# A change to a kernel

A Trainium2 kernel in raw Bass. Each change is traced through the code before it is run; then its result is given, and at the end why.

## The inputs

From the reference program:

~~~python
kernel_name = 'mk_prb_d1_jaxref_r8_18a394'
~~~

The reference program's inputs, by name, type and shape:

~~~text
L0_attn_x: float32 [8, 512, 128]
L0_attn_c_attn_w: float32 [384, 128]
L0_attn_c_attn_b: float32 [384]
L0_attn_q2l_w: float32 [32, 8]
L0_attn_q2l_b: float32 [32]
L0_attn_kv2l_w: float32 [32, 8]
L0_attn_kv2l_b: float32 [32]
L0_attn_l2o_w: float32 [8, 32]
L0_attn_l2o_b: float32 [8]
L0_attn_wqk_w: float32 [32, 32]
L0_attn_wqk_b: float32 [32]
L0_attn_cproj_w: float32 [128, 128]
L0_attn_cproj_b: float32 [128]
L0_ffn_router_w: float32 [7, 128]
L0_ffn_routing_bias: float32 [7]
L0_ffn_sw1: float32 [352, 128]
L0_ffn_sw2: float32 [128, 352]
L0_ffn_sw3: float32 [352, 128]
L0_ffn_ew1: float32 [7, 352, 128]
L0_ffn_ew2: float32 [7, 128, 352]
L0_ffn_ew3: float32 [7, 352, 128]
~~~

## The kernel

This version passes the check below. Parts that the changes do not touch are left out, as marked.

~~~python
import numpy as np
import concourse.bass as bass
from concourse import mybir
from contextlib import ExitStack
F32 = mybir.dt.float32
F32R = mybir.dt.float32r
BF16 = mybir.dt.bfloat16
I32 = mybir.dt.int32
U32 = mybir.dt.uint32
ALU = mybir.AluOpType
ACT = mybir.ActivationFunctionType
AX = mybir.AxisListType
B, T, C = 8, 512, 128
H = 16
HD = C // H
L = 32
I = 352
E = 7
P = 128
N = B * T
NT = N // P
HG = P // L
G_PER_PAIR = H // HG
PAIRS = B // 2
PT = 2 * T
QT = T // P
STEPS = PAIRS * H
GROUPS = STEPS // HG
SLOTS = 5
SBANKS = 3
KROWS = 3 * L
SROWS = KROWS + 2
VW = HD + 1
# ... lines 34 to 36 left out
IC = [P, P, I - 2 * P]
TC = 512
TT = TC // P
CHUNKS = N // TC
CW = C + 2
YRING = 4
ETILES = NT + E - 1
ETABLE = ETILES + 2
MASKED = -3.0e38
SCALE = float(L) ** -0.5
FIRST, LAST = -3, STEPS + 4
# ... lines 48 to 50 left out
TENSOR_ORDER = ('SSTSTTTSSTSTSTST', 'SSSTTTSTSTTSSSTT')
# ... lines 52 to 60 left out
XW = ETABLE // XL
KH, KL, QH, QL = range(4)
# ... lines 63 to 65 left out
    at, out = 0, {}
# ... lines 67 to 74 left out
LATE, LATE_W = columns(cosr=T, sinr=T, mask=T, wqk=P, wqk_b=1, lat_b=4)
# ... lines 76 to 78 left out
        part = np.asarray(parts[name], np.float32)
        out[:, where] = part.reshape(P, -1)
    return out
def key_tile(b, slot):
    return slot if b == 0 else QT - 1 - slot
# ... lines 84 to 91 left out
    mask = np.zeros((P, T), np.float32)
# ... lines 93 to 101 left out
        "cosr": np.tile(cos, (HG, 1)).astype(np.float32),
        "sinr": np.tile(sin * sign, (HG, 1)).astype(np.float32),
# ... lines 104 to 109 left out
def build(nc, d, out):
    ctx = ExitStack()
    with ctx:
        def keep(name, shape, dt):
            return ctx.enter_context(nc.sbuf_tensor(name, shape, dt))
        def sem(name):
            return ctx.enter_context(nc.semaphore(name))
        def under(*parts):
            with ExitStack() as below:
                return [below.enter_context(nc.sbuf_tensor(*part)) for part in parts]
        bank = [ctx.enter_context(nc.psum_tensor(f"bank{i}", [P, 512], F32)) for i in range(8)]
        latent = nc.dram_tensor("latent", [2, 2, C, N], F32, kind="Internal").ap()
        sorted_x = nc.dram_tensor("sorted_x", [ETABLE * P, CW], F32, kind="Internal").ap()
        early = keep("early", [P, EARLY_W], F32)
        tile_expert = keep("tile_expert", [P, ETABLE], I32)
        const_row = keep("const_row", [P, C], F32)
        w13H, = under(("w13H", [C, E, 2 * I], F32R))
        dkq = keep("dkq", [P, 4, 2, PT], F32R)
        attn_stack = ExitStack()
        with attn_stack:
            def sb(name, shape, dt):
                return attn_stack.enter_context(nc.sbuf_tensor(name, shape, dt))
            late = sb("late", [P, LATE_W], F32)
            wout = sb("wout", [C, C], F32)
            wl2 = sb("wl2", [KROWS, 4, P], F32R)
            v_all = sb("v_all", [P, NT, VB, VW], F32)
            w13, w2 = under(("w13", [C, E, 2 * I], F32), ("w2", [P, E, 3, C], F32))
# ... lines 137 to 156 stand in the diff
        rstd = sb("rstd", [P, NT], F32)
        shift = sb("shift", [P, NT], F32)
        fold = sb("fold", [P, FOLD_W], F32)
        shared = sb("shared", [P, SHARED_W], F32)
        wl2_raw = sb("wl2_raw", [KROWS, 4, P], F32)
# ... lines 162 to 174 left out
        hT = sb("hT", [P, 2, 3, TC], F32)
# ... lines 176 to 187 left out
        before, cnt, nt_e, end_e, off_e = (sb(name, [P, E], F32) for name in ("before", "cnt", "nt_e", "end_e",
                                                                             "off_e"))
        tot = pr
        tk1, tk2, tq1, tq2 = (dkq[:, kind, 1, :].bitcast(F32) for kind in range(4))
# ... lines 192 to 203 left out
        cosr, sinr, wqk = late[:, LATE["cosr"]], late[:, LATE["sinr"]], late[:, LATE["wqk"]]
        wqk_b, lat_b = late[:, LATE["wqk_b"]], late[:, LATE["lat_b"]]
# ... lines 206 to 219 left out
        wl_high, wl_low = sem("wl_high"), sem("wl_low")
        xc_high, xc_low = sem("xc_high"), sem("xc_low")
        qk_ready, qk_high, qk_low = sem("qk_ready"), sem("qk_high"), sem("qk_low")
        latent_out, stk_set = sem("latent_out"), [sem(f"stk_set{G}") for G in range(3)]
        fb_ready, fb_used = sem("fb_ready"), sem("fb_used")
        k0_added, k0_high, k0_low = sem("k0_added"), sem("k0_high"), sem("k0_low")
        q0_added, q0_ready, q0_high, q0_full, q0_low = (sem("q0_added"), sem("q0_ready"), sem("q0_high"),
                                                        sem("q0_full"), sem("q0_low"))
# ... lines 228 to 232 left out
        row_sorted = sem("row_sorted")
        VG = 3
# ... lines 235 to 242 stand in the diff
            @block.sync
# ... lines 244 to 250 stand in the diff
                sp.dma_start(wl2_raw[:], d["wl2"]).then_inc(wl2_in, 16)
                sp.dma_start(late[:], d["late"]).then_inc(late_in, 16)
                sp.wait_ge(pad_in, 16)
                for i in range(ETABLE // 4):
                    sp.dma_start(sorted_x[4 * P * i:4 * P * (i + 1), :].rearrange("(p a) c -> p a c", p=P),
                                 pad[:]).then_inc(pad_out, 16)
                def store_base(c):
# ... lines 258 to 278 stand in the diff
                            sp.dma_start(stk[L * r:L * (r + 1), 0, :, :].bitcast(F32),
                                         latent[hl, :, 2 * L:3 * L, 0:PT].rearrange("k i n -> i k n")
# ... lines 281 to 286 stand in the diff
                for G in range(3):
                    sp.wait_ge(stk_set[G], 48)
            @block.gpsimd
            def _(pool):
                nc.gpsimd.memset(v_all[:, :, :, HD], 1.0).then_inc(v_clear, 1)
                for s in range(CHUNKS):
# ... lines 293 to 301 left out
                def scatter(count):
                    for _ in range(count):
                        t = next(tiles)
                        pool.indirect_dma_start(sorted_x, bass.IndirectOffsetOnAxis(pos[:, t:t + 1], 0), xn[:, t, :],
                                                None).then_inc(row_sorted, 16)
                def add_halves(t1, t2, f, used, added):
                    half = slice(T * f, T * (f + 1))
                    pool.wait_ge(fb_used, used)
                    nc.gpsimd.tensor_tensor(t1[:, half], t1[:, half], t2[:, half], ALU.add).then_inc(added, 1)
                def low_half(kind, full, high, f, ready, low):
                    half = slice(T * f, T * (f + 1))
                    pool.wait_ge(ready, f + 1)
                    nc.gpsimd.tensor_tensor(dkq[:, kind, 0, half], full[:, half], dkq[:, high, 0, half].bitcast(F32),
                                            ALU.subtract).then_inc(low, 1)
                tiles = iter(range(NT))
                pool.wait_ge(pos_ready, 1)
# ... lines 318 to 336 stand in the diff
            @block.scalar
            def _(act):
                act.dma_start(early[:], d["early"]).then_inc(early_in, 16)
                def root(s):
                    act.wait_ge(var_ready, s + 1)
                    cols = slice(TT * s, TT * (s + 1))
# ... lines 343 to 424 left out
            def _(pe):
# ... lines 426 to 451 left out
                def fold_bias():
                    pe.wait_ge(m1_copied, 1)
                    for g in range(G_PER_PAIR):
                        last = nc.tensor.matmul(FB[:, C:C + 1], oproj[:, g, :], kvb, start=(g == 0),
                                                stop=(g == G_PER_PAIR - 1), skip_group_check=True)
                    last.then_inc(o_ready, 1)
                def fold_out():
                    pe.wait_ge(o_spread, 2)
                    nc.tensor.matmul(FB[:, 2 * C:3 * C], m1T[:], cprojT, start=True, stop=True,
                                     skip_group_check=True).then_inc(wout_ready, 1)
                def fold_const():
                    pe.wait_ge(wout_copied, 1)
                    nc.tensor.matmul(FB[:, 3 * C:4 * C], o_rep[:], cprojT, start=True, stop=False,
# ... lines 465 to 471 stand in the diff
                    if s:
                        values(s - 1)
                    if s in FOLDS:
                        FOLDS[s]()
# ... lines 476 to 479 left out
                def latents(c):
                    for k in range(2):
                        if c:
                            pe.wait_ge(qk_low, 2 * (c - 1) + k + 1)
                        split_product(QB[k][:], wq1H[:, k, :], wq1L[:, k, :], xcH[:, c % 2, :], xcL[:, c % 2, :]
                                      ).then_inc(qk_ready, 1)
# ... lines 486 to 489 left out
                def shared_hidden(c, k):
                    u = 3 * c + k
                    if u >= 2:
                        pe.wait_ge(sh_gate, u - 1)
                    for half in range(2):
                        cols = slice(half * I + P * k, half * I + P * k + IC[k])
                        last = split_product(HB[2 * (u % 2) + half][0:IC[k], :], w13sH[:, cols], w13sL[:, cols],
                                             xcH[:, c % 2, :], xcL[:, c % 2, :])
                    last.then_inc(sh_ready, 1)
                def project(c, place):
                    if (c, place) not in PROJECT:
                        return
                    n = PROJECT[c, place]
                    k, f, ab = PIECES[n]
                    if n == 0:
                        pe.wait_ge(stk_set[0], 48)
                        pe.wait_ge(wl_low, 1)
                        pe.wait_ge(pos_ready, 1)
                    else:
# ... lines 509 to 514 stand in the diff
                    if f:
                        pe.wait_ge(q0_full, f)
# ... lines 517 to 527 stand in the diff
                def prefix():
# ... lines 529 to 533 left out
                                     start=True, stop=True, skip_group_check=True).then_inc(prefix_ready, 1)
# ... lines 535 to 543 stand in the diff
                    shared_hidden(c, 0)
# ... lines 545 to 559 stand in the diff
                def norm_stats(s):
                    i = s
                    dve.wait_ge(x_in[i], 16)
                    for t in range(TT * i, TT * (i + 1)):
                        last = nc.vector.bn_stats(stats[:, t, :], x[:, i, t % TT, :])
                    last.then_inc(stats_ready, 1)
                    dve.wait_ge(stats_ready, s + 1)
                    for t in range(TT * i, TT * (i + 1)):
                        last = nc.vector.bn_aggr(mv[:, t, :], stats[:, t, :])
                    last.then_inc(mean_ready, 1)
# ... lines 570 to 579 left out
                def fold_heads():
                    dve.wait_ge(m1_ready, 1)
                    nc.vector.tensor_copy(m1T[:], FB[:, 0:C]).then_inc(m1_copied, 1)
                def fold_bias():
                    dve.wait_ge(o_ready, 1)
                    nc.vector.tensor_tensor(o_col[:], FB[:, C:C + 1], out_b, ALU.add).then_inc(o_spread, 1)
                    dve.wait_ge(o_spread, 1)
                    nc.vector.tensor_scalar(o_rep[:], ones, o_col[:, 0:1], None, ALU.mult).then_inc(o_spread, 1)
                def fold_out():
                    dve.wait_ge(wout_ready, 1)
                    nc.vector.tensor_copy(wout[:], FB[:, 2 * C:3 * C]).then_inc(wout_copied, 1)
                def fold_const():
# ... lines 592 to 598 stand in the diff
                for s in range(1, CHUNKS):
                    if s + 1 < CHUNKS:
                        norm_stats(s + 1)
                    inverse(s)
                    if s in FOLDS:
                        FOLDS[s]()
                dve.wait_ge(wq_high, 1)
# ... lines 606 to 614 stand in the diff
                    ins.then_inc(routed, 1)
                    dve.wait_ge(routed, chained[0])
                def clip_logits():
                    dve.wait_ge(v_copied, len(VGROUPS))
                    chain(nc.vector.tensor_tensor(lg[:], v_all[:, :, H, 0:E].rearrange("p t e -> p e t"),
                                                  router_b.unsqueeze(2).to_broadcast([P, E, NT]), ALU.add))
# ... lines 621 to 718 left out
                def shared_gate(c, k):
                    u = 3 * c + k
                    dve.wait_ge(sh_silu, u + 1)
                    if c >= 2:
                        dve.wait_ge(so_ready, c - 1)
                    nc.vector.tensor_tensor(hT[0:IC[k], c % 2, k, :], h1[0:IC[k], u % 2, :],
                                            HB[2 * (u % 2) + 1][0:IC[k], :], ALU.mult).then_inc(sh_gate, 1)
                def rope(c, place):
                    if (c, place) not in PROJECT:
                        return
                    n = PROJECT[c, place]
                    k, f, ab = PIECES[n]
                    half = slice(T * f, T * (f + 1))
                    if n == 0:
                        dve.wait_ge(late_in, 16)
                    dve.wait_ge(fb_ready, n + 1)
                    nc.vector.scalar_tensor_tensor(((tq1, tq2), (tk1, tk2))[k][ab][:, half], FB[:],
                                                   lat_b[:, 2 * k + ab:2 * k + ab + 1], (cosr, sinr)[ab],
                                                   ALU.add, ALU.mult).then_inc(fb_used, 1)
                def shared_add(c):
# ... lines 739 to 750 stand in the diff
                    latent_low(c)
# ... lines 752 to 759 stand in the diff
                    rope(c, 2)
# ... lines 761 to 773 stand in the diff
    yn = sb("yn", [P, 2, 2 * QT, C], F32)
    yT = sb("yT", [C, QT * P], F32)
    xres = sb("xres", [P, 2 * QT, C], F32)
    scratch = sb("scratch", [P, 2, T], BF16)
    mx = sb("mx", [P, 2, 2 * QT], F32)
# ... lines 779 to 791 left out
    cosr, sinr, mask = late[:, LATE["cosr"]], late[:, LATE["sinr"]], late[:, LATE["mask"]]
    wqk, wqk_b, lat_b = late[:, LATE["wqk"]], late[:, LATE["wqk_b"]], late[:, LATE["lat_b"]]
    S = bank[0:SBANKS]
# ... lines 795 to 808 stand in the diff
    st_ready, exp_done, cut_done, pv_done = sem("st_ready"), sem("exp_done"), sem("cut_done"), sem("pv_done")
# ... lines 810 to 821 left out
    XT, YE, GT = bank[4], bank[5], bank[6:8]
# ... lines 823 to 835 left out
        pair, part = (n - 20) // H, (n - 20) % H
# ... lines 837 to 845 left out
    with nc.Block() as block:
        @block.sync
        def _(sp):
            def fill(m):
                g, h, slot = m // HG, m % HG, m % SLOTS
                if h == 0 and g:
                    sp.wait_ge(kl_ready, 2 * g)
                    sp.wait_ge(qh_ready, 2 * g)
                    sp.wait_ge(ql_ready, 2 * g)
                if m >= SLOTS:
                    sp.wait_ge(st_ready, 8 * (m - SLOTS) + 8)
                rows = slice(L * h, L * (h + 1))
                for r, parts in enumerate((slice(KH, QH + 1, 2), slice(KH, QL + 1, 3), slice(KL, QH + 1))):
                    sp.dma_start(KQ[L * r:L * (r + 1), :, slot, :].bitcast(F32),
# ... lines 860 to 866 stand in the diff
                    sp.wait_ge(mxT_copied, m + 1)
                    for hl in range(2):
                        sp.dma_start(KQ[KROWS + hl:KROWS + hl + 1, 1, m % SLOTS, :].bitcast(F32),
                                     mxT[:, m % 2, hl, :].bitcast(F32)).then_inc(mx_in[m % 2], 16)
# ... lines 871 to 873 left out
            for half in range(2):
                sp.wait_ge(o_added, 2 * (PAIRS - 1) + half + 1)
# ... lines 876 to 879 left out
        def _(pool):
# ... lines 881 to 884 left out
            def add_q(G, f):
                half = slice(T * f, T * (f + 1))
                pool.wait_ge(pa_used, 8 * (G - 1) + 4 + 2 * f + 2)
                nc.gpsimd.tensor_tensor(tq1[:, half], tq1[:, half], tq2[:, half], ALU.add).then_inc(q_added, 1)
# ... lines 889 to 893 left out
            def low_q(G, f):
                half = slice(T * f, T * (f + 1))
                pool.wait_ge(qf_ready, 2 * (G - 1) + f + 1)
                nc.gpsimd.tensor_tensor(dkq[:, QL, G % 2, half], tq2[:, half], dkq[:, QH, G % 2, half].bitcast(F32),
                                        ALU.subtract).then_inc(ql_ready, 1)
            WORK = {(0, 0): (add_q, 1, 1),
# ... lines 900 to 904 left out
                    (3, -1): (add_q, 0, 0),
# ... lines 906 to 918 stand in the diff
                for slot in range(QT):
                    if 0 <= n < STEPS:
                        pool.wait_ge(exp_done, 8 * n + 2 * slot + 2)
                        step = min(PW[slot], PCOLS - PW[slot])
                        diag = prob[:, n % 4, slot, 0:2 * step].rearrange("p (b k) -> p b k", b=2)[:, :, 0:P]
# ... lines 924 to 938 left out
        def _(act):
            def high_k(G, f):
                half = slice(T * f, T * (f + 1))
                act.wait_ge(k_added, 2 * (G - 1) + f + 1)
                if G >= 2 and f == 0:
                    for m in range(HG * (G - 2), HG * (G - 1)):
                        act.wait_ge(filled[m % SLOTS], 48 * (m // SLOTS + 1))
                nc.scalar.copy(dkq[:, KH, G % 2, half], tk1[:, half]).then_inc(kh_ready, 1)
            def load_latents(G, r):
                pair, g = G // G_PER_PAIR, G % G_PER_PAIR
                if r == 0:
                    act.wait_ge(pa_ready, 8 * (G - 2))
                act.dma_start(stk[L * r:L * (r + 1), G % 2, :, :].bitcast(F32),
                             latent[(0, 0, 1)[r], :, L * g:L * (g + 1), PT * pair:PT * (pair + 1)
                                    ].rearrange("k i n -> i k n")).then_inc(stk_in[G % 2], 16)
# ... lines 954 to 959 left out
            def high_q(G, f):
                half = slice(T * f, T * (f + 1))
                act.wait_ge(wq_ready, 2 * (G - 1) + f + 1)
                nc.scalar.activation(dkq[:, QH, G % 2, half], M[:], ACT.Identity, bias=wqk_b).then_inc(qh_ready, 1)
            def full_q(G, f):
                half = slice(T * f, T * (f + 1))
                nc.scalar.activation(tq2[:, half], M[:], ACT.Identity, bias=wqk_b).then_inc(qf_ready, 1)
# ... lines 967 to 982 left out
            def load_w13(es):
                if es.start == 0:
                    act.wait_ge(pa_ready, 8 * GROUPS - 8)
                    act.wait_ge(kl_ready, 2 * GROUPS - 2)
                    act.wait_ge(wq_ready, 2 * GROUPS - 2)
# ... lines 988 to 1003 stand in the diff
                    load_latents(G + 1, part)
                if n in ROWS_AT:
                    load_rows(ROWS_AT[n])
                if n in W13_AT:
                    load_w13(slice(*W13_AT[n]))
# ... lines 1009 to 1071 left out
        def _(pe):
# ... lines 1073 to 1078 left out
            def value_round(pair, j, first, final):
# ... lines 1080 to 1087 left out
                for b in range(2):
                    cell, at = prob_at(b, j)
                    for hp in range(2):
                        q = 2 * b + hp
                        last = nc.tensor.matmul(Y[L * q:L * q + VW, c0:T],
# ... lines 1093 to 1095 left out
                if final:
                    last.then_inc(pv_done, 1)
            def project(G, part, ab):
                f = part % 2
                kd = 2 - 2 * (part // 2) + ab
# ... lines 1101 to 1111 stand in the diff
                nc.tensor.matmul(out_, wH, aL, start=False, stop=False)
                return nc.tensor.matmul(out_, wL, aH, start=False, stop=True)
            def x_transpose(t):
                if t % XW == 0:
                    pe.wait_ge(xs_in[t // XW], 16)
                if t == 0:
                    pe.wait_ge(exp_done, 8 * STEPS)
# ... lines 1119 to 1158 left out
            def scores(m, i):
                b = i % 2
                q = QT - 1 - key_tile(b, i // 2)
                w = max(P * (q + 1), 2 * P)
                k = 8 * m + i
                if i == 0:
                    pe.wait_ge(filled[m % SLOTS], 48 * (m // SLOTS + 1))
                if k >= SBANKS:
                    pe.wait_ge(s_max, k - SBANKS + 1)
                nc.tensor.matmul(S[k % SBANKS][:, 0:w], KQ[0:KROWS, 1, m % SLOTS, T * b + P * q:T * b + P * (q + 1)],
                                 KQ[0:KROWS, 0, m % SLOTS, T * b:T * b + w], start=True, stop=True).then_inc(s_ready, 1)
            def scores_by_key(n, i):
# ... lines 1171 to 1180 left out
                nc.tensor.matmul(ST[b][:, 0:T - q0], KQ[0:SROWS, 0, n % SLOTS, T * b + P * j:T * b + P * (j + 1)],
                                 KQ[0:SROWS, 1, n % SLOTS, T * b + q0:T * (b + 1)], start=True, stop=True
                                 ).then_inc(st_ready, 1)
            def latent_scores(G, f):
                pe.wait_ge(q_added, 2 * (G - 1) + f + 1)
# ... lines 1186 to 1194 stand in the diff
                if n == STEPS:
                    x_transpose(0)
                if n == STEPS + 2:
                    x_transpose(1)
                    hidden(0)
                kinds = TENSOR_ORDER[n % 2]
                for at in range(len(kinds) + 1):
                    m = n + 1
                    if at == MAX_T_AT[n % 2] and 0 <= m < STEPS:
                        pe.wait_ge(s_max, 8 * m + 8)
# ... lines 1205 to 1221 left out
                    if (n % 2, at) == SUMS_AT and pair is not None:
                        pe.wait_ge(y_copied, pair + 1)
                        m_free()
                        Z = M[:].rearrange("p (b q c) -> p q b c", b=2, q=QT)
# ... lines 1226 to 1230 left out
                    if at == OUT_AT[n % 2] and pair is not None:
                        m_free()
                        for t in range(QT):
                            last = nc.tensor.matmul(M[:, C * t:C * (t + 1)], yT[:, P * t:P * (t + 1)], wout[:],
                                                    start=True, stop=True, skip_group_check=True)
                        last.then_inc(out_ready, 1)
                        issued["o"] += 1
                    pair = values_of(n)
                    if (n % 2, at) in VALUES_AT and pair is not None:
                        for j, first, final in VALUES_AT[n % 2, at]:
# ... lines 1241 to 1247 stand in the diff
            x_transpose(2)
            pe.wait_ge(z_used, STEPS // 2)
            for half in range(2):
                for t in range(QT):
                    last = nc.tensor.transpose(bank[2 + half][:, P * t:P * (t + 1)],
                                               yn[:, (PAIRS - 1) % 2, QT * half + t, :], ident)
                last.then_inc(ynT_ready, 1)
            gate_transpose(0)
            for half in range(2):
                pe.wait_ge(ynT_copied, 2 * (PAIRS - 1) + half + 1)
                for t in range(QT):
                    last = nc.tensor.matmul((Y, M)[half][:, C * t:C * (t + 1)], (yT, ysb)[half][:, P * t:P * (t + 1)],
# ... lines 1260 to 1264 left out
            for t in range(2, ETILES + 2):
# ... lines 1266 to 1269 left out
                if t <= ETILES:
                    gate_transpose(t - 1)
# ... lines 1272 to 1279 stand in the diff
                t1, t2 = ((tk1, tk2), (tq1, tq2))[part // 2]
                kd = 2 - 2 * (part // 2) + ab
                if G > 1 and part // 2 == 0 and ab == 0:
                    dve.wait_ge(kl_ready, 2 * (G - 2) + f + 1)
                if G > 1 and part // 2 == 1 and ab == 0:
# ... lines 1285 to 1292 stand in the diff
                    dve.wait_ge(h_ready, t - 1)
                nc.vector.tensor_tensor(xsL[:, t % 2, :], XT[:, P * (t % 2):P * (t % 2 + 1)],
                                        xsH[:, t % 2, :].bitcast(F32), ALU.subtract).then_inc(xs_low, 1)
            def split_expert(e):
                if e == 0:
                    for m in range(STEPS - HG, STEPS):
                        dve.wait_ge(filled[m % SLOTS], 48 * (m // SLOTS + 1))
                dve.wait_ge(w13_in[W13_PART[e]], 16)
                nc.vector.tensor_copy(w13H[:, e, :], w13[:, e, :]).then_inc(w_high, 1)
                dve.wait_ge(w_high, e + 1)
# ... lines 1303 to 1311 stand in the diff
                    if (n, i) in SPLIT:
                        split_expert(SPLIT[n, i])
                    if n in (STEPS + 1, STEPS + 2) and i == 0:
                        low_xT(n - STEPS - 1)
                    m = n + 1
                    if i == MAX_LOW_AT[n % 2] and 0 <= m < STEPS:
                        dve.wait_ge(mxT_high, m + 1)
                        nc.vector.tensor_tensor(mxT[:, m % 2, 1, :], MXT, mxT[:, m % 2, 0, :].bitcast(F32),
                                                ALU.subtract).then_inc(mxT_copied, 1)
# ... lines 1321 to 1330 left out
                    if i == SUMS_USED_AT and pair is not None:
                        Z = M[:].rearrange("p (t h c) -> p t h c", t=2 * QT, h=2)
# ... lines 1333 to 1337 left out
                            dve.wait_ge(ynT_ready, 2 * (batches - 1))
# ... lines 1339 to 1359 stand in the diff
                    dve.wait_ge(silu_done, t + 1)
                    if t >= 2:
                        dve.wait_ge(gT_ready, t - 1)
                    nc.vector.tensor_tensor(gg[:, t % 2, :], g1[:, t % 2, :], bank[2 * (t % 2) + 1][:, 0:I], ALU.mult
                                            ).then_inc(gate_done, 1)
                if t % XW == 0:
                    last = min(t + XW, ETILES)
# ... lines 1367 to 1409 left out
    kinds = np.stack([block_diagonal(w.T, HG) for w in (q2l, q2l[swap], kv2l, kv2l[swap])], axis=1)
# ... lines 1411 to 1436 left out
        "wl2": np.tile(kinds, (3, 1, 1)),
# ... lines 1438 to 1449 left out
~~~

## The check

Each version is built for the chip and then run in the instruction-level simulator with its race detector on. The run must end, and the outputs must be finite and agree with the reference within bounds. A version can fail by a data race, a semaphore race, a deadlock, NaN or inf, wrong values, a read of memory that it has not written, or a refusal by the build. The simulator fills memory that was never written with NaN and refuses most reads of bytes that still belong to an earlier tile.

## Change 1, to the kernel above

~~~diff
--- before.py
+++ after.py
@@ -137,20 +137,25 @@
             w13L, = under(("w13L", [C, E, 2 * I], F32R))
             stk = sb("stk", [KROWS, 2, 2, PT], F32R)
             turns = [sb(name, [P, PT], F32) for name in ("tk1", "tk2", "tq1", "tq2")]
+            KQ_first, = under(("KQ_first", [P, 2, SLOTS, PT], F32R))
+            filled = [sem(f"filled{i}") for i in range(SLOTS)]
+            pa_ready, pa_used = sem("pa_ready"), sem("pa_used")
+            shared_state = (KQ_first, turns, filled, pa_ready, pa_used)
             base_out = [sem(f"base_out{i}") for i in range(OUT_SEMS)]
             prologue(nc, d, bank, sem, early, tile_expert, const_row, wout, wl2, v_all, late, stk, dkq, latent, sorted_x, out,
-                     base_out)
+                     base_out, shared_state)
             attention(nc, d, bank, sem, sb, early, late, wout, wl2, v_all, stk, turns, dkq, (w13, w13H, w13L, w2),
-                      latent, tile_expert, const_row, sorted_x, out, under, base_out)
+                      latent, tile_expert, const_row, sorted_x, out, under, base_out, shared_state)
 def prologue(nc, d, bank, sem, early, tile_expert, const_row, wout, wl2, v_all, late, stk, dkq, latent, sorted_x, out,
-             base_out):
+             base_out, shared_state):
+    KQ_first, turns, filled, pa_ready, pa_used = shared_state
     tmp = ExitStack()
     with tmp:
         def sb(name, shape, dt):
             return tmp.enter_context(nc.sbuf_tensor(name, shape, dt))
         x = sb("x", [P, CHUNKS, TT, C], F32)
+        xnT = sb("xnT", [C, N], F32)
         xn = sb("xn", [P, NT, CW], F32)
-        xnT = sb("xnT", [C, N], F32)
         stats = sb("stats", [P, NT, 6], F32)
         mv = sb("mv", [P, NT, 2], F32)
         sd = sb("sd", [P, NT], F32)
@@ -235,8 +240,10 @@
         VGROUPS = [list(range(NT))[k:k + VG] for k in range(0, NT, VG)]
         def groups_of(s):
             return [j for j, ts in enumerate(VGROUPS) if ts[-1] // TT == s]
+        def shared_bank(c):
+            return SY if c < CHUNKS - 1 else HB[0]
         PIECES = [(k, f, ab) for k in (1, 0) for f in range(2) for ab in range(2)]
-        PROJECT = {(3, 2): 0, (4, 1): 1, (4, 2): 2, (5, 1): 3, (5, 2): 4, (6, 0): 5, (6, 1): 6, (6, 2): 7}
+        PROJECT = {(c, place): 2 * (c - 3) + place - 1 for c in range(3, 7) for place in (1, 2)}
         XT, VBK, HB, QB, SY, FB = bank[0:2], bank[2:4], bank[0:4], bank[4:6], bank[6], bank[7]
         X3 = d["x"].rearrange("(t p) c -> p t c", p=P)
         with nc.Block() as block:
@@ -244,7 +251,7 @@
             def _(sp):
                 for i in range(CHUNKS):
                     sp.dma_start(x[:, i, :, :], X3[:, TT * i:TT * (i + 1), :]).then_inc(x_in[i], 16)
-                    if i == 2:
+                    if i == 0:
                         sp.dma_start(fold[:], d["fold"]).then_inc(fold_in, 16)
                 sp.dma_start(shared[:], d["shared"]).then_inc(shared_in, 16)
                 sp.dma_start(pad[:], d["pad"]).then_inc(pad_in, 16)
@@ -258,21 +265,23 @@
                     sp.wait_ge(so_added, c + 1)
                     sp.dma_start(out[TC * c:TC * (c + 1), :].rearrange("(t p) c -> p t c", p=P),
                                  x[:, c, :, :]).then_inc(base_out[c % OUT_SEMS], 16)
+                def load_latents(G):
+                    for r, hl in enumerate((0, 0, 1)):
+                        sp.dma_start(stk[L * r:L * (r + 1), G, :, :].bitcast(F32),
+                                     latent[hl, :, L * G:L * (G + 1), 0:PT].rearrange("k i n -> i k n")
+                                     ).then_inc(stk_set[G], 16)
                 for c in range(CHUNKS):
                     cols = slice(TC * c, TC * (c + 1))
+                    if c == 2:
+                        sp.wait_ge(latent_out, 64)
+                        load_latents(0)
                     sp.wait_ge(qk_high, 2 * c + 2)
                     sp.wait_ge(qk_low, 2 * c + 2)
-                    if c == 2:
-                        sp.wait_ge(latent_out, 64)
                     for hl, tile in enumerate((qkH, qkL)):
                         sp.dma_start(latent[hl, :, :, cols].rearrange("k c n -> c k n"), tile[:].bitcast(F32)
                                      ).then_inc(latent_out, 16)
-                    if c in (2, 5):
-                        G = (2, 5).index(c)
-                        for r, hl in enumerate((0, 0, 1)):
-                            sp.dma_start(stk[L * r:L * (r + 1), G, :, :].bitcast(F32),
-                                         latent[hl, :, L * G:L * (G + 1), 0:PT].rearrange("k i n -> i k n")
-                                         ).then_inc(stk_set[G], 16)
+                    if c == 5:
+                        load_latents(1)
                     if c == CHUNKS - 1:
                         sp.wait_ge(fb_ready, len(PIECES))
                         for r, hl in enumerate((0, 0, 1)):
@@ -281,6 +290,16 @@
                                          ).then_inc(stk_set[2], 16)
                     if c:
                         store_base(c - 1)
+                sp.wait_ge(xc_high, CHUNKS)
+                sp.wait_ge(xc_low, CHUNKS)
+                for i in range(2):
+                    sp.wait_ge(base_out[i], 32)
+                sp.wait_ge(k0_low, 2)
+                sp.wait_ge(q0_high, 2)
+                sp.wait_ge(q0_low, 2)
+                for r, parts in enumerate((slice(KH, QH + 1, 2), slice(KH, QL + 1, 3), slice(KL, QH + 1))):
+                    sp.dma_start(KQ_first[L * r:L * (r + 1), :, 0, :].bitcast(F32),
+                                 dkq[0:L, parts, 0, :].bitcast(F32)).then_inc(filled[0], 16)
                 store_base(CHUNKS - 1)
                 sp.wait_ge(latent_out, 32 * CHUNKS)
                 sp.wait_ge(late_in, 16)
@@ -318,19 +337,19 @@
                 pool.wait_ge(weights_set, 1)
                 pool.wait_ge(ids_set, 1)
                 pool.wait_ge(pad_out, 16 * (ETABLE // 4))
-                scatter(12)
+                scatter(11)
                 add_halves(tk1, tk2, 0, 2, k0_added)
-                scatter(6)
+                scatter(7)
                 add_halves(tk1, tk2, 1, 4, k0_added)
-                scatter(4)
+                scatter(5)
                 add_halves(tq1, tq2, 0, 6, q0_added)
                 low_half(KL, tk1, KH, 0, k0_high, k0_low)
-                scatter(2)
+                scatter(3)
                 add_halves(tq1, tq2, 1, 8, q0_added)
                 low_half(KL, tk1, KH, 1, k0_high, k0_low)
-                scatter(8)
                 low_half(QL, tq2, QH, 0, q0_full, q0_low)
                 low_half(QL, tq2, QH, 1, q0_full, q0_low)
+                scatter(6)
                 pool.wait_ge(row_sorted, 16 * NT)
                 pool.wait_ge(k0_low, 2)
                 pool.wait_ge(q0_low, 2)
@@ -465,7 +484,7 @@
                                      skip_group_check=True)
                     nc.tensor.matmul(FB[:, 3 * C:4 * C], cbv, wout[:], start=False, stop=True,
                                      skip_group_check=True).then_inc(const_ready, 1)
-                FOLDS = {2: fold_heads, 4: fold_bias, 5: fold_out, 7: fold_const}
+                FOLDS = {0: fold_heads, 4: fold_bias, 6: fold_out}
                 pe.wait_ge(early_in, 16)
                 for s in range(CHUNKS):
                     transposes(s)
@@ -509,6 +528,16 @@
                         pe.wait_ge(fb_used, n)
                     nc.tensor.matmul(FB[:], wl2[:, 2 * k + ab, :], stk[:, 0, k, T * f:T * (f + 1)], start=True, stop=True
                                      ).then_inc(fb_ready, 1)
+                def project_next(n):
+                    part, ab = n // 2, n % 2
+                    k, f = 1 - part // 2, part % 2
+                    if n == 0:
+                        pe.wait_ge(stk_set[1], 48)
+                        pe.wait_ge(qk_low, 2 * CHUNKS)
+                    if n >= 2:
+                        pe.wait_ge(pa_used, n - 1)
+                    nc.tensor.matmul(QB[n % 2][:], wl2[:, 2 * k + ab, :], stk[:, 1, k, T * f:T * (f + 1)], start=True,
+                                     stop=True).then_inc(pa_ready, 1)
                 def query_product(f):
                     pe.wait_ge(q0_added, f + 1)
                     pe.wait_ge(fb_used, len(PIECES))
@@ -517,11 +546,11 @@
                     nc.tensor.matmul(FB[:], wqk, tq1[:, T * f:T * (f + 1)], start=True, stop=True).then_inc(q0_ready, 1)
                 def shared_out(c):
                     pe.wait_ge(sh_gate, 3 * c + 3)
-                    if c:
+                    if 0 < c < CHUNKS - 1:
                         pe.wait_ge(so_added, c)
                     for t in range(TT):
                         for k in range(3):
-                            last = nc.tensor.matmul(SY[:, C * t:C * (t + 1)], hT[0:IC[k], c % 2, k, P * t:P * (t + 1)],
+                            last = nc.tensor.matmul(shared_bank(c)[:, C * t:C * (t + 1)], hT[0:IC[k], c % 2, k, P * t:P * (t + 1)],
                                                     w2s[0:IC[k], k, :], start=(k == 0), stop=(k == 2),
                                                     skip_group_check=True)
                     last.then_inc(so_ready, 1)
@@ -535,9 +564,6 @@
                 pe.wait_ge(xt_copied, CHUNKS)
                 pe.wait_ge(v_copied, len(VGROUPS))
                 for c in range(CHUNKS):
-                    if c:
-                        pe.wait_ge(xc_low, c + 1)
-                        latents(c)
                     project(c, 0)
                     if c == 0:
                         pe.wait_ge(ws_low, 1)
@@ -545,15 +571,30 @@
                     if c == 1:
                         prefix()
                     project(c, 1)
+                    if c == CHUNKS - 1:
+                        break
                     shared_hidden(c, 1)
+                    if c + 1 < CHUNKS:
+                        pe.wait_ge(xc_low, c + 2)
+                        latents(c + 1)
+                    if c == 0:
+                        fold_const()
                     shared_hidden(c, 2)
                     project(c, 2)
-                    if c == 7:
-                        query_product(1)
                     if c:
                         shared_out(c - 1)
-                    if c == 6:
+                    if c == CHUNKS - 2:
                         query_product(0)
+                project_next(0)
+                shared_hidden(CHUNKS - 1, 1)
+                project_next(1)
+                query_product(1)
+                shared_out(CHUNKS - 2)
+                project_next(2)
+                project_next(3)
+                shared_hidden(CHUNKS - 1, 2)
+                for n in range(4, 8):
+                    project_next(n)
                 shared_out(CHUNKS - 1)
             @block.vector
             def _(dve):
@@ -592,7 +633,7 @@
                     dve.wait_ge(const_ready, 1)
                     nc.vector.tensor_tensor(const_row[:], FB[:, 3 * C:4 * C], cproj_b, ALU.add
                                             ).then_inc(const_copied, 1)
-                FOLDS = {4: fold_heads, 6: fold_bias, 7: fold_out}
+                FOLDS = {3: fold_heads, 7: fold_bias}
                 norm_stats(0)
                 inverse(0)
                 norm_stats(1)
@@ -606,9 +647,6 @@
                 nc.vector.tensor_tensor(wq1L[:].rearrange("p k c -> p (k c)"), wq1,
                                         wq1H[:].rearrange("p k c -> p (k c)").bitcast(F32), ALU.subtract
                                         ).then_inc(wq_low, 1)
-                dve.wait_ge(wl_high, 1)
-                nc.vector.tensor_tensor(wl2[L:2 * L, :, :], wl2_raw[L:2 * L, :, :], wl2[L:2 * L, :, :].bitcast(F32),
-                                        ALU.subtract).then_inc(wl_low, 1)
                 chained = [0]
                 def chain(ins):
                     chained[0] += 1
@@ -739,12 +777,22 @@
                     dve.wait_ge(so_ready, c + 1)
                     for t in range(TT * c, TT * (c + 1)):
                         row = x[:, c, t % TT, :]
-                        last = nc.vector.scalar_tensor_tensor(row, SY[:, C * (t % TT):C * (t % TT + 1)],
+                        last = nc.vector.scalar_tensor_tensor(row, shared_bank(c)[:, C * (t % TT):C * (t % TT + 1)],
                                                               w_shared[:, t:t + 1], row, ALU.mult, ALU.add)
                     last.then_inc(so_added, 1)
+                def rope_next(n):
+                    part, ab = n // 2, n % 2
+                    half = slice(T * (part % 2), T * (part % 2 + 1))
+                    kd = 2 - 2 * (part // 2) + ab
+                    dve.wait_ge(pa_ready, n + 1)
+                    nc.vector.scalar_tensor_tensor(turns[n // 4 * 2 + ab][:, half], QB[n % 2][:], lat_b[:, kd:kd + 1],
+                                                   (cosr, sinr)[ab], ALU.add, ALU.mult).then_inc(pa_used, 1)
                 low(0)
-                fold_const()
+                fold_out()
                 clip_logits()
+                dve.wait_ge(wl_high, 1)
+                nc.vector.tensor_tensor(wl2[L:2 * L, :, :], wl2_raw[L:2 * L, :, :], wl2[L:2 * L, :, :].bitcast(F32),
+                                        ALU.subtract).then_inc(wl_low, 1)
                 for c in range(CHUNKS):
                     if c + 1 < CHUNKS:
                         low(c + 1)
@@ -752,8 +800,12 @@
                     rope(c, 0)
                     route(c, 0)
                     shared_gate(c, 0)
+                    if c == CHUNKS - 1:
+                        break
                     rope(c, 1)
                     route(c, 1)
+                    if c == 0:
+                        fold_const()
                     shared_gate(c, 1)
                     route(c, 2)
                     shared_gate(c, 2)
@@ -761,13 +813,22 @@
                     route(c, 3)
                     if c:
                         shared_add(c - 1)
+                rope_next(0)
+                shared_gate(CHUNKS - 1, 1)
+                rope_next(1)
+                shared_add(CHUNKS - 2)
+                rope_next(2)
+                rope_next(3)
+                shared_gate(CHUNKS - 1, 2)
+                for n in range(4, 8):
+                    rope_next(n)
                 shared_add(CHUNKS - 1)
 def attention(nc, d, bank, sem, sb, early, late, wout, wl2, v_all, stk, turns, dkq, expert_weights, latent, tile_expert,
-              const_row, sorted_x, out, under, base_out):
+              const_row, sorted_x, out, under, base_out, shared_state):
     _, g1 = under(("before_g1", [P, (SLOTS - 1) * PT], F32), ("g1", [P, 2, I], F32))
     _, gg = under(("before_gg", [P, (2 * SLOTS - 1) * PT], F32), ("gg", [P, 2, I], F32))
     KQ = sb("KQ", [P, 2, SLOTS, PT], F32R)
-    tk1, tk2, tq1, tq2 = turns
+    _, (tk1, tk2, tq1, tq2), filled, pa_ready, pa_used = shared_state
     w13, w13H, w13L, w2 = expert_weights
     prob = sb("prob", [P, 4, QT, PCOLS], F32)
     ysb = sb("ysb", [P, T], F32)
@@ -795,14 +856,10 @@
     ST = bank[SBANKS:SBANKS + 2]
     Y, PA, M = bank[5], bank[6], bank[7]
     MXT = M[0:2 * QT, 0:P]
-    def projected(G, part, ab):
-        return PA if G > 1 else (PA, ST[0], ST[1])[(2 * part + ab) % 3]
     y_clear, minus_set, ones_set = sem("y_clear"), sem("minus_set"), sem("ones_set")
     stk_in = [sem(f"stk_in{i}") for i in range(2)]
-    pa_ready, pa_used = sem("pa_ready"), sem("pa_used")
     k_added, q_added, kh_ready, kl_ready = sem("k_added"), sem("q_added"), sem("kh_ready"), sem("kl_ready")
     wq_ready, qh_ready, qf_ready, ql_ready = sem("wq_ready"), sem("qh_ready"), sem("qf_ready"), sem("ql_ready")
-    filled = [sem(f"filled{i}") for i in range(SLOTS)]
     mx_in = [sem(f"mx_in{i}") for i in range(2)]
     s_ready, s_max = sem("s_ready"), sem("s_max")
     mxT_ready, mxT_high, mxT_copied = sem("mxT_ready"), sem("mxT_high"), sem("mxT_copied")
@@ -860,7 +917,6 @@
                                  dkq[rows, parts, g % 2, :].bitcast(F32)).then_inc(filled[slot], 16)
             for i in range(OUT_SEMS):
                 sp.wait_ge(base_out[i], 16 * CHUNKS // OUT_SEMS)
-            fill(0)
             for n in range(FIRST, LAST):
                 m = n + 1
                 if 0 <= m < STEPS:
@@ -906,13 +962,14 @@
                     (3, 0): (low_k, 0, 0)}
             def turn(n, slot):
                 G, part = chunk(n)
-                if (part, slot) in WORK:
+                if (part, slot) in WORK and (n, slot) != (FIRST, 0):
                     op, back, f = WORK[part, slot]
                     if live(G - back):
                         op(G - back, f)
+            add_q(1, 0)
+            add_q(1, 1)
             add_k(1, 0)
             add_k(1, 1)
-            add_q(1, 0)
             low_k(1, 0)
             for n in range(FIRST, LAST):
                 turn(n, -1)
@@ -988,16 +1045,16 @@
                     act.wait_ge(ql_ready, 2 * GROUPS - 2)
                 act.dma_start(w13[:, es, :], d["w13"][:, es, :]).then_inc(w13_in[W13_PART[es.start]], 16)
             ROWS_AT, W2_AT = {4: 3, 20: 4, 51: 0, 53: 1, 55: 2}, 62
+            high_q(1, 0)
+            full_q(1, 0)
+            for f in range(2):
+                high_k(1, f)
             act.wait_ge(minus_set, 1)
             for i in range(OUT_SEMS):
                 act.wait_ge(base_out[i], 16 * CHUNKS // OUT_SEMS)
             act.dma_start(KQ[KROWS:SROWS, 0, :, :].bitcast(F32).rearrange("h s (a n) -> h (s a) n", n=T),
                           ysb[0:SROWS - KROWS, :].unsqueeze(1).to_broadcast([SROWS - KROWS, SLOTS * PT // T, T])
                           ).then_inc(ones_set, 16)
-            for f in range(2):
-                high_k(1, f)
-            high_q(1, 0)
-            full_q(1, 0)
             for n in range(FIRST, LAST):
                 G, part = chunk(n)
                 if part < 3 and live(G + 1):
@@ -1101,11 +1158,8 @@
                 use = 8 * (G - 1) + 2 * part + ab
                 if part == 0 and ab == 0 and G >= 3:
                     pe.wait_ge(stk_in[G % 2], 48 * ((G - 1) // 2))
-                if G >= 2:
-                    pe.wait_ge(pa_used, use)
-                elif use >= 3:
-                    pe.wait_ge(pa_used, use - 2)
-                nc.tensor.matmul(projected(G, part, ab)[:], wl2[:, kd, :], stk[:, G % 2, 1 - part // 2, T * f:T * (f + 1)], start=True,
+                pe.wait_ge(pa_used, use)
+                nc.tensor.matmul(PA[:], wl2[:, kd, :], stk[:, G % 2, 1 - part // 2, T * f:T * (f + 1)], start=True,
                                  stop=True).then_inc(pa_ready, 1)
             def split_product(out_, wH, wL, aH, aL):
                 nc.tensor.matmul(out_, wH, aH, start=True, stop=False)
@@ -1186,9 +1240,8 @@
                 m_free()
                 nc.tensor.matmul(M[:], wqk, tq1[:, T * f:T * (f + 1)], start=True, stop=True).then_inc(wq_ready, 1)
                 issued["wq"] += 1
-            for part in range(4):
-                for ab in range(2):
-                    project(1, part, ab)
+            for i in range(8):
+                scores(0, i)
             latent_scores(1, 0)
             for n in range(FIRST, LAST):
                 G, part = chunk(n)
@@ -1241,7 +1294,7 @@
                             value_round(pair, j, first, final)
                     if at < len(kinds):
                         i = kinds[:at].count(kinds[at])
-                        if kinds[at] == "S" and 0 <= n + 2 < STEPS:
+                        if kinds[at] == "S" and 1 <= n + 2 < STEPS:
                             scores(n + 2, i)
                         if kinds[at] == "T" and 0 <= n < STEPS:
                             scores_by_key(n, i)
@@ -1272,8 +1325,6 @@
                 last_product(t - 2)
         @block.vector
         def _(dve):
-            nc.vector.memset(ysb[0:SROWS - KROWS, :], -1.0).then_inc(minus_set, 1)
-            nc.vector.memset(Y[:], 0.0).then_inc(y_clear, 1)
             def rope(G, part, ab):
                 f = part % 2
                 half = slice(T * f, T * (f + 1))
@@ -1285,8 +1336,21 @@
                     dve.wait_ge(wq_ready, 2 * (G - 2) + f + 1)
                     dve.wait_ge(ql_ready, 2 * (G - 2) + f + 1)
                 dve.wait_ge(pa_ready, 8 * (G - 1) + 2 * part + ab + 1)
-                nc.vector.scalar_tensor_tensor((t1, t2)[ab][:, half], projected(G, part, ab)[:], lat_b[:, kd:kd + 1], (cosr, sinr)[ab],
+                nc.vector.scalar_tensor_tensor((t1, t2)[ab][:, half], PA[:], lat_b[:, kd:kd + 1], (cosr, sinr)[ab],
                                                ALU.add, ALU.mult).then_inc(pa_used, 1)
+            def row_max(m, i):
+                b = i % 2
+                q = QT - 1 - key_tile(b, i // 2)
+                w = P * (q + 1)
+                k = 8 * m + i
+                dve.wait_ge(s_ready, k + 1)
+                if k >= 2:
+                    dve.wait_ge(s_max, k - 1)
+                if i == 0 and m >= 2:
+                    dve.wait_ge(mxT_ready, m - 1)
+                nc.vector.tensor_tensor_reduce(scratch[:, i % 2, 0:w], S[k % SBANKS][:, 0:w], mask[:, T - w:T],
+                                               1.0, MASKED, ALU.add, ALU.max,
+                                               mx[:, m % 2, QT * b + q:QT * b + q + 1]).then_inc(s_max, 1)
             def low_xT(t):
                 dve.wait_ge(xs_high, t + 1)
                 if t >= 2:
@@ -1303,9 +1367,10 @@
                 nc.vector.tensor_tensor(w13L[:, e, :], w13[:, e, :], w13H[:, e, :].bitcast(F32), ALU.subtract
                                         ).then_inc(w_low, 1)
             SPLIT = {(62, 2): 0, (62, 4): 1, (62, 6): 2, (63, 1): 3, (63, 3): 4, (63, 5): 5, (64, 1): 6}
-            for part in range(4):
-                for ab in range(2):
-                    rope(1, part, ab)
+            for i in range(8):
+                row_max(0, i)
+            nc.vector.memset(ysb[0:SROWS - KROWS, :], -1.0).then_inc(minus_set, 1)
+            nc.vector.memset(Y[:], 0.0).then_inc(y_clear, 1)
             for n in range(FIRST, LAST):
                 G, part = chunk(n)
                 for i in range(9):
@@ -1339,21 +1404,8 @@
                         o = yn[:, batches % 2, :, HD * head:HD * (head + 2)].rearrange("p t (h d) -> p t h d", h=2)
                         nc.vector.tensor_tensor(o, Z[:, :, :, 0:HD], rz[:].unsqueeze(3).to_broadcast([P, 2 * QT, 2, HD]),
                                                 ALU.mult).then_inc(z_used, 1)
-                    if i < 8 and 0 <= n + 2 < STEPS:
-                        m = n + 2
-                        b = i % 2
-                        q = QT - 1 - key_tile(b, i // 2)
-                        w = P * (q + 1)
-                        k = 8 * m + i
-                        dve.wait_ge(s_ready, k + 1)
-                        if k >= 2:
-                            dve.wait_ge(s_max, k - 1)
-                        if i == 0 and m >= 2:
-                            dve.wait_ge(mxT_ready, m - 1)
-                        nc.vector.tensor_tensor_reduce(scratch[:, i % 2, 0:w], S[k % SBANKS][:, 0:w], mask[:, T - w:T],
-                                                       1.0, MASKED, ALU.add, ALU.max,
-                                                       mx[:, m % 2, QT * b + q:QT * b + q + 1]
-                                                       ).then_inc(s_max, 1)
+                    if i < 8 and 1 <= n + 2 < STEPS:
+                        row_max(n + 2, i)
             dve.wait_ge(xres_in, 32 * PAIRS)
             for t in range(ETILES + 2):
                 if t < ETILES:
~~~

### Trace

1. Hunks in order.
- Allocation: `KQ_first` through `under`; `filled`, `pa_ready`, `pa_used` made early; `xnT` placed right after `x`.
- `shared_bank`, `PROJECT`: the last shared output goes to bank 0; pieces start at (3, 1).
- SP: `fold` loaded after x chunk 0; `load_latents(0)` moved before the c=2 stores; step 0 filled into `KQ_first`.
- Pool: scatter counts 11, 7, 5, 3, 6.
- PE: FOLDS {0, 4, 6}; `project_next` on banks 4 and 5; `latents(c + 1)` inside chunk c; new tail.
- DVE: FOLDS {3, 7}; `wl_low` later; `rope_next`; new tail.
- Attention: `projected`, `fill(0)` and the group 1 projections go; scores and `row_max` of step 0 come first; Pool and Act openings are reordered.

2. Is `KQ_first` the memory that `KQ` later names? `under` closes its stack at once, nothing is allocated between it and `prologue`, and `tmp` closes at the end. `KQ` is the first kept tensor in `attention`, so it starts at the same address with the same shape [P, 2, 5, 1024]. Slot 0 is bytes 0–4095 and 20480–24575.

3. Which prologue bytes lie there? `x` is 8·4·128·4 = 16384 bytes, so 0–4095 are x chunks 0 and 1. `xnT` is 16384–32767, so the other run is its columns 1024–2047. Growth of the prologue is nil, since only two tensors swap places.

4. Are those bytes dead at the fill? SP has issued `store_base(0)` to `store_base(6)`. It waits `base_out[0]` and `base_out[1]` at 32. Those are exactly stores 0, 4 and 1, 5 if `OUT_SEMS` is 4. That constant is not printed. With 2, other DMAs could fill the count; with 8 the wait would never pass. The value 32 fits 4, the quota that `16 * CHUNKS // OUT_SEMS` then names. For `xnT`, `xc_high` and `xc_low` at 8 cover the splits, and `low(7)` follows `clip_logits`, which waits all of `v_copied`, so the value matmuls are over.

5. Are the fill's sources ready? It needs KH, KL, QH, QL of slot 0. `k0_low` 2 follows `k0_high` through the wait in `low_half`; `q0_high` 2 and `q0_low` 2 are waited. The three DMAs add 48 to `filled[0]`, and `scores(0, 0)` waits 48. The next user, step 5, waits `st_ready` 8 and brings it to 96. Rows 0–95 are filled, and scores read `KQ[0:KROWS]`. The ones DMA writes rows 96 and 97 only.

6. Latents: at c=2 just four stores (chunks 0, 1) have been issued, so `latent_out` 64 is exact and columns 0:1024 are covered. `load_latents(1)` comes after this. The third load overwrites stk slot 0 behind `fb_ready` 8.

7. `project_next` by hand. n=0 waits `qk_low` 16, freeing both banks 4 and 5. n=2 waits `pa_used` 1, the reader of n=0; n=7 waits 6, the reader of n=5. `rope_next(n)` waits `pa_ready` n+1 and writes `turns`, allocated apart from the prologue's `dkq` views. Index k = 1 − part//2 gives `2*k + ab` = kd. Totals reach 8, which `project(2, 0, 0)` and `add_q(1, 1)` expect.

8. Bank 0 for `shared_out(7)`: hidden (7,1) is u=22, using banks 0 and 1; (7,2) uses 2 and 3. `sh_gate` 24 means the gate of u=22 has finished, which followed its silu. Bank 6 is not written, so skipping `so_added` is covered. `hT[1]` of chunk 5 is guarded by `so_ready` 6.

9. Folds: can PE and DVE block each other? PE at s=4 waits `m1_copied` from DVE s=3. PE at s=6 waits `o_spread` 2 from DVE s=7; before the change s=5 waited on s=6, the same lead. DVE `fold_out` follows `low(0)` and PE has issued its matmul after `o_spread`. In chunk 0, DVE `fold_const` waits for the PE matmul issued after hidden (0,1) and `latents(1)`; those need `low(1)` and `latent_low(0)`, both earlier on DVE. Could `prefix` overwrite bank 7 early? It follows hidden (1,0), which waits `sh_gate` 2, and gate (0,1) follows DVE `fold_const` on a queue the Trainium skill (VectorE, PSUM page) calls strict FIFO.

10. Latents one chunk ahead: `latents(c + 1)` waits `xc_low` c+2 and `qk_low` for chunk c; both come at DVE's start of chunk c. With c=3: `low(4)`, then `latent_low(3)`, whose matmuls were issued in chunk 2. No cycle among the printed engines.

11. Does the earlier first piece close a cycle? PE at (3, 1) waits `pos_ready`, and `rope(3, 1)` now precedes `route(3, 1)`. If routing ended in `route(3, 1)` or later, DVE and PE would block. Those route lines are left out. Likewise `break` drops `route(7, 1..3)`, whose content is unseen.

12. The tail: PE runs `query_product(1)`, which waits `q0_full` 1, before hidden (7,2). Formerly hidden (7,2) came first. If Act's unchanged stream had the first query copy after silu (7,2), this would hang. Act's lines are left out, so this remains open. DVE's tail mirrors PE's: rope 0, gate (7,1), rope 1, add 6, ropes 2 and 3, gate (7,2), ropes 4–7, add 7.

13. Pool scatters total 32 = NT, and the wait on `row_sorted` follows.

14. Attention opening: `scores(0, 3)` waits `s_max` 1, and `row_max` starts DVE with nothing ahead of it. The main loops now start at m=1, so k=8 continues the counts. `add_q(1, 1)` runs up front and the (FIRST, 0) entry is skipped; the definition of `chunk` is left out, but the entry `(0, 0): (add_q, 1, 1)` fits. Act's `high_q(1, 0)` waits `latent_scores`, which needs step 0 scores and `q_added` 1; neither needs Act. `high_k` then frees Pool's `low_k`. DVE memsets have no wait of their own; they stand behind the `row_max(0, i)`, which wait for step 0 scores.

15. Weighing: no printed line shows a fault. The riskiest new access is the fill of `KQ_first` over live prologue tensors, closed by the `base_out` and `xc_low` waits. The residual danger is a hang through the unseen Act or routing order, possible but unsupported by a printed line. The forecast is a pass.

Verdict before the run: it passes the check (chance of passing: 68 in 100).

### Result

The version read memory that it had not written, or went out of bounds.

~~~text
RuntimeError: Attempt to read data for sbuf tensor KQ (id: 70) accessed memory that's potentially conflicting with
  - KQ_first (line 119, 
~~~

## Trying a fix

The message says that a read through tensor `KQ` (id 70) met bytes that conflict with `KQ_first`; it is cut after "line 119, ". Change 1 makes SP fill slot 0, rows 0 to 95, through `KQ_first`, counting `filled[0]` to 48, and removes `fill(0)`. `attention` then discards that handle with `_` and allocates a second tensor `KQ` over the same address. `scores(0, 0)` waits for 48 and reads slot 0 as `KQ`, whose bytes `KQ_first` last wrote. Equal addresses do not make one owner. A repair has to use one handle from fill to last read, and still reserve the space. Binding `KQ` to the passed handle does this and keeps the early fill. `stk`, `dkq`, `late`, `wl2` and the turn tensors already cross as handles.

~~~diff
--- before.py
+++ after.py
@@ -828,6 +828,6 @@
     _, g1 = under(("before_g1", [P, (SLOTS - 1) * PT], F32), ("g1", [P, 2, I], F32))
     _, gg = under(("before_gg", [P, (2 * SLOTS - 1) * PT], F32), ("gg", [P, 2, I], F32))
-    KQ = sb("KQ", [P, 2, SLOTS, PT], F32R)
-    _, (tk1, tk2, tq1, tq2), filled, pa_ready, pa_used = shared_state
+    sb("KQ", [P, 2, SLOTS, PT], F32R)
+    KQ, (tk1, tk2, tq1, tq2), filled, pa_ready, pa_used = shared_state
     w13, w13H, w13L, w2 = expert_weights
     prob = sb("prob", [P, 4, QT, PCOLS], F32)
~~~

Every attention read and write of the ring now names the tensor that SP filled, so slot 0 has one owner. The `sb("KQ", ...)` call still reserves the same range, so later addresses and the space total stay as they were, and no semaphore count changes. A second fault may have been hidden behind the first score, in the reordered attention opening or in the left-out lines. The first product was reached, which makes a prologue hang unlikely; a pass is expected. Chance of passing: 84 in 100.

The patched version passed the check.

The pass confirms that the refusal came from two names for one ring, and that no second fault lay behind it in this check; the patched version was not run on a chip. The addresses, data and waits are the same as before, so the patch quiets the ownership check rather than mending what the program does. It gives up nothing: the early fill and its overlap stay.

## Why change 1 failed

The deciding rule is in the statement of the check: most reads of bytes that still belong to an earlier tile are refused. Before the change `fill(0)` wrote the slot under the name that the scores read. By the printed allocation order both names start at one address with one shape, and the counted wait orders the read, so on a chip the scores would get the right bytes (not run).

The trace in hindsight. Step 5 went wrong. It counted the DMAs into `KQ_first` as filling what `scores(0, 0)` reads as `KQ[0:KROWS]`. Step 2 had already established two tensors on the same bytes, but asked only whether addresses and shapes agree. It was assumed that a write under one name counts for the other.

The statement of the check says otherwise, and both names stand in the printed lines. So does the unpacking `_, (tk1, tk2, tq1, tq2), filled, pa_ready, pa_used = shared_state`, which throws the first tensor away while it takes over the turn tensors as the same objects.

Step 15 therefore named the fill over the prologue tensors as the riskiest access, not the later read that was refused, and closed it with waits, which answer ordering and not ownership; its "no printed line shows a fault" was false. The hangs left open in steps 11 and 12 did not occur: the patched version keeps that code and its run ends. Recounted, the byte ranges of step 3 and the counts of step 7 hold.

To carry over. When a change moves a buffer's first write ahead of the allocation that the reader uses, check that each read goes through the tensor object under which its bytes were last written; matching address, shape and semaphore counts do not satisfy a checker that tracks which tensor owns the bytes.
